# A change to a kernel

A Trainium2 kernel in raw Bass. Each change is traced through the code before it is run; then its result is given, and at the end why.

## The inputs

From the reference program:

~~~python
kernel_name = 'mk_sandwich_d1_jaxref_r8_6a6fe5'
~~~

The reference program's inputs, by name, type and shape:

~~~text
L0_attn_x: float32 [4, 512, 128]
L0_attn_w_qkv: float32 [384, 128]
L0_attn_w_out: float32 [128, 128]
L0_ffn_router_w: float32 [128, 8]
L0_ffn_w1: float32 [8, 128, 128]
L0_ffn_w2: float32 [8, 128, 128]
L0_ffn_shared_gate_up: float32 [128, 256]
L0_ffn_shared_down: float32 [128, 128]
L0_ffn_shared_gate_w: float32 [128, 1]
~~~

## The kernel

This version passes the check below. Parts that the changes do not touch are left out, as marked.

~~~python
import math
from contextlib import ExitStack
import concourse.bass as bass
from concourse import mybir
F32 = mybir.dt.float32
F32R = mybir.dt.float32r
U32 = mybir.dt.uint32
ACT = mybir.ActivationFunctionType
ALU = mybir.AluOpType
AX = mybir.AxisListType
P = 128
B, T, D = 4, 512, 128
NT = T // P
H, HD = 16, 8
G = 4
HG = H // G
KEYS = 64
KB = NT * KEYS
SNAKE = 23
E = 8
RC = E + 2
VW = 32
QSCALE = float(HD) ** -0.5
EPS = 1e-5
MROW = 96
C_ID, C_SEL = 0, P
C_HM = C_SEL + G * 8 * 32
C_ONE = C_HM + HG
C_VM = C_ONE + G * HG
C_VB = C_VM + 2
C_IO = C_VB + VW
C_END = C_IO + E
def snake_parts():
    rows = T // SNAKE
    return rows - rows % 2, rows * SNAKE
def hidden_bank(n):
    return 4 + n % 2 if n < E + 2 else (2, 4, 3)[(n - E - 2) % 3]
def output_bank(m):
    return (3, 0)[m % 2] if m < E + 1 else 5 + (m - E - 1) % 3
def scalar_k(k):
    return k in (-1, 1, 3, 5)
def weighted(m, tiles=NT):
    b, k = m // (E + 1), m % (E + 1) - 1
    mine = [j for j in range(-1, E) if scalar_k(j) == scalar_k(k)]
    return "yb" if scalar_k(k) else "ya", NT * (len(mine) * b + mine.index(k)) + tiles
def sh_count(n):
    b, k = divmod(n, E + 2)
    return (E + 1) * (b - 1) + (1 if k <= 1 else k)
def program(nc, x, w_qkv, w_out, router_w, w1, w2, gate_up, down, gate_w, consts, out):
    rows, tail = snake_parts()
    with ExitStack() as ctx:
        def sb(name, shape, dt=F32):
            return ctx.enter_context(nc.sbuf_tensor(name, shape, dt))
        def sem(name):
            return ctx.enter_context(nc.semaphore(name))
        cst = sb("cst", [P, C_END])
        sel = sb("sel", [P, G, 8, 32], F32R)
        X = sb("X", [P, B, NT, D])
        XN = sb("XN", [P, 2, NT, D])
# ... lines 60 to 72 left out
        Qs = sb("Qs", [P, 2, G, T], F32R)
# ... lines 74 to 82 left out
        Y = sb("Y", [P, NT, D])
        O = sb("O", [P, 2, NT, D])
        oT = sb("oT", [P, T])
        TR = sb("TR", [P, B, NT, D])
        X3 = sb("X3", [P, NT, D])
        XH = sb("XH", [P, B, T], F32R)
        XL = sb("XL", [P, B, T], F32R)
        w1n = sb("w1n", [P, E, D])
        w1h = sb("w1h", [P, E, D], F32R)
# ... lines 92 to 105 left out
        FO = XN
        LG = sb("LG", [P, B, NT, RC])
        DL = sb("DL", [P, B, NT, E + 1])
        EX = sb("EX", [P, B, NT, E + 1])
        EZ = sb("EZ", [P, B, NT])
        PB = sb("PB", [P, B, NT, E])
        M8 = sb("M8", [P, B, NT, 8])
        I8 = sb("I8", [P, B, NT, 8], U32)
        EQ = sb("EQ", [P, B, 2, NT, E])
        CW = sb("CW", [P, B, NT, E])
        nmx = sb("nmx", [P, B, 3, NT])
        SG = sb("SG", [P, B, NT])
        mh = sb("mh", [P, B, NT])
        ST = sb("ST", [P, 4, B, NT, 6])
        MV = sb("MV", [P, 4, B, NT, 2])
        VE = sb("VE", [P, 4, B, NT])
        RS = sb("RS", [P, 4, B, NT])
        NM = sb("NM", [P, 4, B, NT])
        nhalf = sb("nhalf", [P, NT])
        warm = sb("warm", [P, 1])
        base = sb("base", [P, NT, E + 1])
        ps = [ctx.enter_context(nc.psum_tensor(f"bank{i}", [P, 512], F32)) for i in range(8)]
        S1, S2 = ps[0:2], ps[2:4]
        PA, PBk = ps[4], ps[5]
        PC, PD = ps[6], ps[7]
        names = ("ld_cst ld_wqkv ld_wout ld_w1 ld_w2 ld_gu ld_dwn ld_rw "
                 "selr kones vones mzero nhalf_set base_set wT woT_ps wTh wTl woTr "
                 "w1hs w1ls guhs guls rwhs rwls rwz "
                 "xn xT_ps xh xl qc xk qh ql kc kh kl v_ps vb qs_ps qs ks_ps ks kb_d kb_p "
                 "s1 mx mq mT_ps mev s2 ex pv avc at rd on oT_ps oTs y tr x3n x3T_ps x3h x3l rt lg "
                 "nx dl ez sm rs8 pb m8 i8 eq eqs cw z1 sg "
                 "yc h th_s sh0 sh hp ys ya yb pa fa f1 f2 mh_s step").split()
        S = {n: sem(n) for n in names}
        ld_x = [sem(f"ld_x{b}") for b in range(B)]
        st, ag, ve, pw, nm = ([sem(f"{n}{k}") for k in range(4)] for n in ("st", "ag", "ve", "pw", "nm"))
        stored = [sem(f"stored{b}") for b in range(B)]
        ld_id, kdma = sem("ld_id"), sem("kdma")
        ident = cst[:, C_ID:C_ID + P]
        x_v = x.rearrange("b (t p) d -> b p t d", p=P)
        out_v = out.rearrange("b (t p) d -> b p t d", p=P)
        def bank(t, n, w=P):
            return t[:, 0:n * w].rearrange("p (n w) -> p n w", n=n)
        def y_bank(b):
            return PA if b + 1 < B - 1 else S1[0]
        def x3_bank(b):
            return PA if b + 2 < B - 1 else S1[1]
        def s2_bank(n):
            return n % 2 if n < 8 * (B - 1) else 0
        def snake(src, dst):
            s = src[:, 0:rows * SNAKE].rearrange("p (r two c) -> p r two c", two=2, c=SNAKE)
            d = dst[:, 0:rows * SNAKE].rearrange("p (r two c) -> p r two c", two=2, c=SNAKE)
            return [(s[:, :, 0], d[:, :, 0]), (s[:, :, 1, ::-1], d[:, :, 1]), (src[:, tail:T], dst[:, tail:T])]
        def wait_weighted(engine, m):
            name, value = weighted(m)
            engine.wait_ge(S[name], value)
        block = ctx.enter_context(nc.Block())
        @block.sync
        def _(sp):
# ... lines 164 to 171 left out
            sp.dma_start(gun[:], gate_up.rearrange("d (c f) -> d c f", c=2)).then_inc(S["ld_gu"], 16)
            sp.dma_start(w1n[:], w1.rearrange("e d f -> d e f")).then_inc(S["ld_w1"], 16)
            sp.dma_start(w2n[:], w2.rearrange("e f d -> f e d")).then_inc(S["ld_w2"], 16)
            sp.dma_start(dwn[:], down).then_inc(S["ld_dwn"], 16)
            sp.wait_ge(S["kones"], 1)
            for u in range(2):
                for s in range(NT):
                    sp.dma_start(Kb[MROW:P, u, :, s].bitcast(F32), kone[MROW:P].bitcast(F32)).then_inc(kdma, 16)
            for b in range(B):
                sp.wait_ge(S["f2"], NT * (b + 1))
# ... lines 182 to 185 left out
        def _(pool):
# ... lines 187 to 191 left out
            def w_low(lo, full, hi, hs_, n, signal):
                pool.wait_ge(hs_, n)
                nc.gpsimd.tensor_tensor(lo, full, hi.bitcast(F32), ALU.subtract).then_inc(signal, 1)
            def k_blocks(b):
                pool.wait_ge(S["ld_cst"], 16)
                pool.wait_ge(S["ks"], 2 * b + 2)
                if b >= 2:
                    pool.wait_ge(S["s2"], 8 * (b - 1))
                shape = [MROW, NT, HG, KEYS]
                for g in (2, 3):
                    rows_ = Ks[0:MROW, g].bitcast(F32).rearrange("p (s k) -> p s k", s=NT)
                    nc.gpsimd.tensor_tensor(
                        Kb[0:MROW, b % 2, g], rows_.unsqueeze(2).to_broadcast(shape),
                        cst[0:MROW, C_HM:C_HM + HG].unsqueeze(1).unsqueeze(3).to_broadcast(shape),
                        ALU.mult).then_inc(S["kb_p"], 1)
            def key_columns(b):
                if b >= 1:
                    pool.wait_ge(S["v_ps"], b)
                for to, src, done in ((xkh, xTh, "xh"), (xkl, xTl, "xl")):
                    pool.wait_ge(S[done], 3 * (b + 1))
                    nc.gpsimd.tensor_copy(
                        to[:].rearrange("p s (two k) -> p s two k", two=2),
                        src[:, 0:T:2].rearrange("p (s k) -> p s k", s=NT).unsqueeze(2)
                        .to_broadcast([P, NT, 2, KEYS])).then_inc(S["xk"], 1)
            def router_exp(b):
                pool.wait_ge(S["base_set"], 2)
                pool.wait_ge(S["dl"], 2 * (b + 1))
                nc.gpsimd.tensor_tensor(EX[:, b], base[:], DL[:, b], ALU.pow).then_inc(S["ez"], 2)
            def powers(k, b, n=1):
                pool.wait_ge(ve[k], b + n)
                if k == 0 and b == 0:
                    pool.wait_ge(S["nhalf_set"], 1)
                for c in range(b, b + n):
                    nc.gpsimd.tensor_tensor(RS[:, k, c], VE[:, k, c], nhalf[:], ALU.pow).then_inc(pw[k], 1)
# ... lines 226 to 235 left out
            def add_weighted(b):
                for j in (1, 2):
                    pool.wait_ge(S["yb"], weighted((E + 1) * b + 2 * j + 2)[1])
                    if j == 2:
                        pool.wait_ge(S["pa"], 2 * b + 1)
                    nc.gpsimd.tensor_tensor(Tm[:, 0], Tm[:, 0], Tm[:, j], ALU.add).then_inc(S["pa"], 1)
# ... lines 242 to 263 left out
        def _(pe):
            mm, tp = nc.tensor.matmul, nc.tensor.transpose
            def weights_T():
                pe.wait_ge(ld_id, 16)
                pe.wait_ge(S["ld_wqkv"], 16)
                for c in range(3):
                    i = tp(PC[:, c * P:(c + 1) * P], wqkv_n[:, c], ident)
                i.then_inc(S["wT"], 1)
                pe.wait_ge(S["ld_wout"], 16)
                tp(PD[:, 0:P], wout_n[:], ident).then_inc(S["woT_ps"], 1)
            def x_T(b):
                if b >= 1:
                    pe.wait_ge(S["qs"], G * b - 1)
                if b >= 3:
                    pe.wait_ge(S["yc"], b - 2)
                for t in range(NT):
                    pe.wait_ge(S["xn"], NT * b + t + 1)
                    i = tp(PA[:, t * P:(t + 1) * P], XN[:, b % 2, t], ident)
                i.then_inc(S["xT_ps"], 1)
            def split3(out_, wh, wl, vh, vl):
                mm(out_, wh, vh, start=True, stop=False)
                mm(out_, wl, vh, start=False, stop=False)
                return mm(out_, wh, vl, start=False, stop=True)
            def qkv(b):
                pe.wait_ge(S["xh"], 3 * (b + 1))
                pe.wait_ge(S["xl"], 3 * (b + 1))
                if b == 0:
                    pe.wait_ge(S["wTh"], 1)
                    pe.wait_ge(S["wTl"], 1)
                else:
                    pe.wait_ge(S["vb"], NT * b)
                split3(PBk[:], wqkvh[:, 0], wqkvl[:, 0], xTh[:], xTl[:]).then_inc(S["qc"], 1)
                split3(PA[:, 0:KB], wqkvh[:, 1], wqkvl[:, 1], xTh[:, 0:T:2], xTl[:, 0:T:2]).then_inc(S["kc"], 1)
            def select_k(b):
                if b == 0:
                    pe.wait_ge(S["selr"], 1)
                pe.wait_ge(S["kh"], b + 1)
                pe.wait_ge(S["kl"], b + 1)
                for half in range(2):
                    if half == 1:
                        pe.wait_ge(S["qh"], b + 1)
                        pe.wait_ge(S["ql"], b + 1)
                    for g in (0, 1):
                        o = (PA, PBk)[half][0:MROW, g * KB:(g + 1) * KB]
                        mm(o, sel[:, 2 * half + g, 4:7], kch[:], start=True, stop=False)
                        i = mm(o, sel[:, 2 * half + g, 5:8], kcl[:], start=False, stop=True)
                    i.then_inc(S["ks_ps"], 1)
            def select_q(b, g):
                if g < 2:
                    pe.wait_ge(S["ks"], 2 * b + g + 1)
                else:
                    pe.wait_ge(S["qs"], G * b + g - 1)
                o = (PA, PBk)[g % 2][0:MROW, :]
                mm(o, sel[:, g, 0:3], qch[:], start=True, stop=False)
                mm(o, sel[:, g, 2:5], qcl[:], start=False, stop=True).then_inc(S["qs_ps"], 1)
            def values(b):
                pe.wait_ge(S["qs"], G * b + G)
                pe.wait_ge(S["xk"], 2 * b + 2)
                for s in range(NT):
                    o = PBk[:, s * P:(s + 1) * P]
                    mm(o, xkh[:, s], wqkvh[:, 2], start=True, stop=False)
                    mm(o, xkh[:, s], wqkvl[:, 2], start=False, stop=False)
                    i = mm(o, xkl[:, s], wqkvh[:, 2], start=False, stop=True)
                i.then_inc(S["v_ps"], 1)
            def scores_q(b, s):
                for half in range(2):
                    n = (b * NT + s) * 2 + half
                    if half == 0:
                        pe.wait_ge(S["qs"], G * (b + 1))
                        pe.wait_ge(S["kb_d"], HG * (b + 1))
                    else:
                        pe.wait_ge(S["kb_p"], 2 * (b + 1))
                    if n >= 2:
                        pe.wait_ge(S["mx"], n - 1)
                    for j in range(2):
                        g = 2 * half + j
                        i = mm(S1[n % 2][:, j * 256:(j + 1) * 256], Qs[0:MROW, b % 2, g, s * P:(s + 1) * P],
                               Kb[0:MROW, b % 2, g, s], start=True, stop=True)
                    i.then_inc(S["s1"], 1)
            def max_T(b):
                pe.wait_ge(S["mq"], 2 * (b + 1))
                if b >= 1:
                    pe.wait_ge(S["avc"], NT * b)
                for s in range(NT):
                    i = tp(PC[:, s * P:(s + 1) * P], Mq[:, b % 2, s].bitcast(F32), ident)
                i.then_inc(S["mT_ps"], 1)
            def scores_k(b, s, halves=(0, 1)):
                for half in halves:
                    n = (b * NT + s) * 2 + half
                    pe.wait_ge(S["mev"], 2 * b + half + 1)
                    if b == 0 and s == 0 and half == 0:
                        pe.wait_ge(kdma, 16 * 2 * NT)
                    if n >= 2:
                        pe.wait_ge(S["ex"], n if b == B - 1 else n - 1)
                    for j in range(4):
                        g, pr = 2 * half + j // 2, j % 2
                        i = mm(S2[s2_bank(n)][:, j * P:(j + 1) * P],
                               Kb[:, b % 2, g, s, 2 * pr:2 * pr + 2],
                               Qs[:, b % 2, g, s * P:(s + 1) * P], start=True, stop=True)
                    i.then_inc(S["s2"], 1)
            def attend(b, s):
                if s == 0:
                    pe.wait_ge(S["mev"], 2 * b + 2)
                if NT * b + s >= 1:
                    pe.wait_ge(S["avc"], NT * b + s)
                pe.wait_ge(S["vb"], NT * (b + 1))
                pe.wait_ge(S["vones"], 2)
                for half in range(2):
                    n = (b * NT + s) * 2 + half
                    pe.wait_ge(S["ex"], n + 1)
                    for j in range(4):
                        i = mm(PC[j * VW:(j + 1) * VW, (s % 2) * 2 * P + half * P:(s % 2) * 2 * P + (half + 1) * P],
                               Vb[:, b % 2, s, half * 4 + j], Pr[:, n % 4, j], start=True, stop=True)
                i.then_inc(S["pv"], 1)
            def attend_T(b, s):
                pe.wait_ge(S["avc"], NT * b + s + 1)
                if s == 0 and b >= 1:
                    pe.wait_ge(S["oTs"], b)
                if s == 2:
                    pe.wait_ge(S["on"], 2 * b + 1)
                for half in range(2):
                    c = (s % 2) * 2 * P + half * P
                    i = tp(PD[:, c:c + P], AVs[:, s % 2, half * P:(half + 1) * P], ident)
                i.then_inc(S["at"], 1)
            def output_T(b):
                pe.wait_ge(S["on"], 2 * (b + 1))
                for s in range(NT):
                    i = tp(PD[:, s * P:(s + 1) * P], O[:, b % 2, s], ident)
                i.then_inc(S["oT_ps"], 1)
            def project(b):
                pe.wait_ge(S["oTs"], b + 1)
                if b < B - 2:
                    pe.wait_ge(S["qs"], G * (b + 3))
                elif b < B - 1:
                    pe.wait_ge(S["mx"], 8 * B)
                else:
                    wait_weighted(pe, E - 1)
                for s in range(NT):
                    i = mm(y_bank(b)[:, s * P:(s + 1) * P], oT[:, s * P:(s + 1) * P], woT[:], start=True, stop=True)
                i.then_inc(S["y"], 1)
            def moe_in(b):
                pe.wait_ge(S["x3n"], NT * (b + 1))
                if b < B - 3:
                    pe.wait_ge(S["yc"], b + 2)
                else:
                    pe.wait_ge(S["mx"], 8 * B)
                for s in range(NT):
                    i = tp(x3_bank(b)[:, s * P:(s + 1) * P], X3[:, s], ident)
                i.then_inc(S["x3T_ps"], 1)
            def router(b):
                pe.wait_ge(S["x3h"], b + 1)
                pe.wait_ge(S["x3l"], b + 1)
                pe.wait_ge(S["rwhs"], 1)
                pe.wait_ge(S["rwls"], 1)
                for s in range(NT):
                    xh, xl = XH[:, b, s * P:(s + 1) * P], XL[:, b, s * P:(s + 1) * P]
                    o = x3_bank(b)[:, s * RC:(s + 1) * RC]
                    mm(o, xh, rwh[:], start=True, stop=False)
                    mm(o, xh, rwl[:], start=False, stop=False)
                    i = mm(o, xl, rwh[:], start=False, stop=True)
                i.then_inc(S["rt"], 1)
            weights_T()
            x_T(0)
            qkv(0)
            select_k(0)
            for g in range(G):
                select_q(0, g)
            scores_q(0, 0)
            x_T(1)
            values(0)
            scores_q(0, 1)
            qkv(1)
            scores_q(0, 2)
            select_k(1)
            scores_q(0, 3)
            for i in range(B - 1):
                p1 = i + 2 < B
                select_q(i + 1, 0)
                max_T(i)
                for g in range(1, G):
                    select_q(i + 1, g)
                if i >= 1:
                    output_T(i - 1)
                scores_k(i, 0)
                scores_q(i + 1, 0)
                if i >= 1:
                    project(i - 1)
                scores_k(i, 1)
                attend(i, 0)
                scores_q(i + 1, 1)
                if i >= 2:
                    moe_in(i - 2)
                values(i + 1)
# ... lines 457 to 470 left out
                if p1:
                    select_k(i + 2)
                attend_T(i, 2)
                attend(i, 3)
                attend_T(i, 3)
            def hidden(n, wh, wl, b):
                if b == 0:
                    if n == 0:
                        pe.wait_ge(S["vb"], NT * B)
                        pe.wait_ge(S["qs"], G * B)
                        pe.wait_ge(S["yc"], B - 2)
                        pe.wait_ge(S["lg"], B - 3)
                    elif n >= 2:
                        pe.wait_ge(S["sh0"], max(1, n - 2))
                        if n == 3:
                            pe.wait_ge(S["hp"], 1)
                elif n < E + 5:
                    if n == E + 2:
                        pe.wait_ge(S["ex"], 8 * B)
                    elif n == E + 3:
                        pe.wait_ge(S["sh0"], E)
# ... lines 492 to 499 left out
            def outputs(n, lhs, w):
                if n < E + 1:
                    if n == 0:
                        pe.wait_ge(S["ex"], 8 * (B - 1))
                    elif n == 1:
                        pe.wait_ge(S["yc"], B - 1)
                    else:
                        wait_weighted(pe, n - 2)
                elif n < E + 4:
                    pe.wait_ge(*((S["sh0"], E + 1), (S["avc"], NT * B), (S["oTs"], B))[n - E - 1])
                else:
                    wait_weighted(pe, n - 3)
# ... lines 512 to 514 left out
            def gate(b):
                hidden((E + 2) * b, guh[:, 0], gul[:, 0], b)
            def up(b):
                hidden((E + 2) * b + 1, guh[:, 1], gul[:, 1], b)
            def expert_h(b, e):
                hidden((E + 2) * b + 2 + e, w1h[:, e], w1l[:, e], b)
            def shared_o(b):
                pe.wait_ge(S["hp"], b + 1)
                outputs((E + 1) * b, (hs0 if b == 0 else hs)[:, 3], dwn[:])
            def expert_o(b, e):
                if b == 0:
                    pe.wait_ge(S["sh0"], e + 2)
                else:
                    pe.wait_ge(S["sh"], (E + 1) * (b - 1) + e + 2)
                outputs((E + 1) * b + 1 + e, (hs0 if b == 0 else hs)[:, e % 3], w2n[:, e])
# ... lines 530 to 596 left out
        def _(act):
            A = nc.scalar.activation
            act.dma_start(X[:, 0], x_v[0]).then_inc(ld_x[0], 16)
            act.dma_start(cst[:, 0:P], consts[:, 0:P]).then_inc(ld_id, 16)
            def normalise_x(b):
                act.wait_ge(nm[0], b + 1)
                act.wait_ge(ld_x[b], 16)
                if b >= 2:
                    act.wait_ge(S["xT_ps"], b - 1)
                for t in range(NT):
                    A(XN[:, b % 2, t], X[:, b, t], ACT.Identity, scale=RS[:, 0, b, t:t + 1],
                      bias=NM[:, 0, b, t:t + 1]).then_inc(S["xn"], 1)
            def x_high(b):
                act.wait_ge(S["xT_ps"], b + 1)
                if b >= 1:
                    act.wait_ge(S["kc"], b)
                    act.wait_ge(S["xk"], 2 * b)
                for s_, d_ in snake(PA, xTh):
                    A(d_, s_, ACT.Copy).then_inc(S["xh"], 1)
            def max_rows(b, half):
                act.wait_ge(S["mT_ps"], b + 1)
                src = PC[MROW:P, 0:T].unsqueeze(1).to_broadcast([P - MROW, 2, T])
                if b >= 2:
                    act.wait_ge(S["s2"], 8 * (b - 1))
                A(Qs[MROW:P, b % 2, 2 * half:2 * half + 2], src, ACT.Copy).then_inc(S["mev"], 1)
            def qk_high(b):
                act.wait_ge(S["qc"], b + 1)
                if b >= 1:
                    act.wait_ge(S["qs_ps"], G * b)
                A(qch[:], PBk[:], ACT.Copy, scale=QSCALE).then_inc(S["qh"], 1)
                act.wait_ge(S["kc"], b + 1)
                if b >= 1:
                    act.wait_ge(S["ks_ps"], 2 * b)
                A(kch[:], PA[:, 0:KB], ACT.Copy).then_inc(S["kh"], 1)
            def o_copy(b):
                act.wait_ge(S["oT_ps"], b + 1)
                if b >= 1:
                    act.wait_ge(S["y"], b)
                A(oT[:], PD[:], ACT.Copy).then_inc(S["oTs"], 1)
            def y_copy(b):
                act.wait_ge(S["y"], b + 1)
                if b >= 1:
                    act.wait_ge(S["tr"], NT * b)
                A(Y[:], bank(y_bank(b), NT), ACT.Copy).then_inc(S["yc"], 1)
            def q_rows(b, g):
                if b >= 2:
                    act.wait_ge(S["s2"], 8 * (b - 1))
                act.wait_ge(S["qs_ps"], G * b + g + 1)
                A(Qs[0:MROW, b % 2, g], (PA, PBk)[g % 2][0:MROW, :], ACT.Copy).then_inc(S["qs"], 1)
            def k_rows(b, half):
                act.wait_ge(S["ks_ps"], 2 * b + half + 1)
                if b >= 1:
                    act.wait_ge(*((S["kb_d"], HG * b) if half == 0 else (S["kb_p"], 2 * b)))
                A(Ks[0:MROW, 2 * half:2 * half + 2], (PA, PBk)[half][0:MROW, :].rearrange(
                    "p (g n) -> p g n", g=2), ACT.Copy).then_inc(S["ks"], 1)
            def attended(b, s):
                n = NT * b + s
                act.wait_ge(S["pv"], n + 1)
                if n >= 2:
                    act.wait_ge(S["at"], n - 1)
                A(AVs[:, s % 2], PC[:, (s % 2) * 2 * P:(s % 2 + 1) * 2 * P], ACT.Copy).then_inc(S["avc"], 1)
            def exps(b, s, halves=(0, 1)):
                for half in halves:
                    n = (b * NT + s) * 2 + half
                    act.wait_ge(S["s2"], n + 1)
                    if n >= 4:
                        act.wait_ge(S["pv"], (n - 4) // 2 + 1)
                    A(Pr[:, n % 4], bank(S2[s2_bank(n)], 4), ACT.Exp).then_inc(S["ex"], 1)
            def normalise_3(b):
                act.wait_ge(nm[2], b + 1)
                if b >= 1:
                    act.wait_ge(S["x3T_ps"], b)
                for t in range(NT):
                    A(X3[:, t], TR[:, b, t], ACT.Identity, scale=RS[:, 2, b, t:t + 1],
                      bias=NM[:, 2, b, t:t + 1]).then_inc(S["x3n"], 1)
            def x3_high(b):
                act.wait_ge(S["x3T_ps"], b + 1)
                A(XH[:, b], x3_bank(b)[:], ACT.Copy).then_inc(S["x3h"], 1)
            def router_exp(b):
                act.wait_ge(S["dl"], 2 * (b + 1))
                A(EX[:, b, :, 0:E], DL[:, b, :, 0:E], ACT.Exp).then_inc(S["ez"], 1)
                A(EX[:, b, :, E:E + 1], DL[:, b, :, E:E + 1], ACT.Exp, scale=-1.0).then_inc(S["ez"], 1)
# ... lines 679 to 681 left out
            act.wait_ge(S["wT"], 1)
            A(wqkvh[:], bank(PC, 3), ACT.Copy).then_inc(S["wTh"], 1)
            x_high(0)
            act.wait_ge(S["woT_ps"], 1)
            A(woT[:], PD[:, 0:P], ACT.Copy).then_inc(S["woTr"], 1)
            act.wait_ge(S["ld_cst"], 16)
            A(kone[MROW:P], cst[MROW:P, C_ONE:C_ONE + G * HG].rearrange("p (g h) -> p g h", g=G).unsqueeze(3)
              .to_broadcast([P - MROW, G, HG, KEYS]), ACT.Copy).then_inc(S["kones"], 1)
            qk_high(0)
            k_rows(0, 0)
            k_rows(0, 1)
            for g in range(G):
                q_rows(0, g)
            normalise_x(1)
            x_high(1)
            act.wait_ge(S["ld_rw"], 32)
            act.wait_ge(S["rwz"], 1)
            A(rwh[:], rwn[:], ACT.Copy).then_inc(S["rwhs"], 1)
            act.wait_ge(S["ld_gu"], 16)
            A(guh[:], gun[:], ACT.Copy).then_inc(S["guhs"], 1)
            qk_high(1)
            k_rows(1, 0)
            k_rows(1, 1)
            normalise_x(2)
            for i in range(B - 1):
                p1 = i + 2 < B
                q_rows(i + 1, 0)
                max_rows(i, 0)
                max_rows(i, 1)
                for g in range(1, G):
                    q_rows(i + 1, g)
                if i >= 1:
                    o_copy(i - 1)
                exps(i, 0)
                if i >= 1:
                    y_copy(i - 1)
                exps(i, 1)
                attended(i, 0)
                if i >= 2:
# ... lines 721 to 730 left out
                attended(i, 2)
                if p1:
                    k_rows(i + 2, 0)
                    k_rows(i + 2, 1)
                attended(i, 3)
                if i >= 2:
                    router_exp(i - 2)
                if i + 3 < B:
                    normalise_x(i + 3)
                if i == 0:
                    act.wait_ge(S["ld_w1"], 16)
                    A(w1h[:], w1n[:], ACT.Copy).then_inc(S["w1hs"], 1)
            def tanh(k):
                n, m = (0, 0) if k < 0 else (k + 2, k + 1)
                act.wait_ge(S["h"], n + 1)
                if m == 0:
                    act.wait_ge(S["s2"], 8 * (B - 1))
                if m >= 2:
                    act.wait_ge(S["sh0"], m - 1)
                A(th[:, m % 2], ps[hidden_bank(n)][:], ACT.Tanh, scale=0.5).then_inc(S["th_s"], 1)
            def silu(b, k):
                n = (E + 2) * b + (0 if k < 0 else k + 2)
                act.wait_ge(S["h"], n + 1)
                if b == 1 and k < 3:
                    act.wait_ge(S["pv"], NT * B)
                elif k < 0:
                    act.wait_ge(S["ys"], (E + 1) * (b - 1) + 1)
# ... lines 758 to 763 left out
            def weight(b, k):
                n = (E + 1) * b + k + 1
                act.wait_ge(S["ys"], n + 1)
                if k < 0:
                    act.wait_ge(S["sg"], b + 1)
                    act.wait_ge(S["tr"], NT * (b + 1))
                else:
                    act.wait_ge(S["cw"], b + 1)
                    if b >= 1:
                        act.wait_ge(S["fa"], b)
                for t in range(NT):
                    A(acc[:, b, t] if k < 0 else Tm[:, k // 2, t], ps[output_bank(n)][:, t * P:(t + 1) * P], ACT.Copy,
                      scale=SG[:, b, t:t + 1] if k < 0 else CW[:, b, t, k:k + 1]).then_inc(S["yb"], 1)
            def finish_out(b):
                act.wait_ge(S["mh_s"], 2 * (b + 1))
                if b >= 2:
                    act.wait_ge(stored[b - 2], 16)
                for t in range(NT):
                    act.wait_ge(S["f1"], NT * b + t + 1)
                    A(FO[:, b % 2, t], acc[:, b, t], ACT.Identity, bias=mh[:, b, t:t + 1]).then_inc(S["f2"], 1)
            i = B - 1
            max_rows(i, 0)
            max_rows(i, 1)
            tanh(-1)
            o_copy(i - 1)
            exps(i, 0, (0,))
            x3_high(i - 2)
            y_copy(i - 1)
            exps(i, 0, (1,))
            tanh(0)
            exps(i, 1)
            tanh(1)
# ... lines 796 to 832 left out
        def _(dve):
            V = nc.vector
            steps = [0]
            def link(ins):
                steps[0] += 1
                ins.then_inc(S["step"], 1)
                dve.wait_ge(S["step"], steps[0])
            def stats(k, b, tiles):
                for t in range(NT):
                    V.bn_stats(ST[:, k, b, t], tiles[t]).then_inc(st[k], 1)
                for t in range(NT):
                    dve.wait_ge(st[k], NT * b + t + 1)
                    V.bn_aggr(MV[:, k, b, t], ST[:, k, b, t]).then_inc(ag[k], 1)
                dve.wait_ge(ag[k], NT * (b + 1))
                V.tensor_scalar(VE[:, k, b], MV[:, k, b, :, 1], EPS, None, ALU.add).then_inc(ve[k], 1)
            def neg_mean(k, b):
                dve.wait_ge(pw[k], b + 1)
                V.scalar_tensor_tensor(out=NM[:, k, b], in0=MV[:, k, b, :, 0], scalar=-1.0, in1=RS[:, k, b],
                                       op0=ALU.mult, op1=ALU.mult).then_inc(nm[k], 1)
            def stats_x(b):
                dve.wait_ge(ld_x[b], 16)
                stats(0, b, [X[:, b, t] for t in range(NT)])
            def x_low(b):
                dve.wait_ge(S["xh"], 3 * (b + 1))
                if b >= 1:
                    dve.wait_ge(S["kc"], b)
                    dve.wait_ge(S["xk"], 2 * b)
                for (s_, d_), (_, h_) in zip(snake(PA, xTl), snake(PA, xTh)):
                    V.tensor_tensor(d_, s_, h_.bitcast(F32), ALU.subtract).then_inc(S["xl"], 1)
            def qk_low(b):
                dve.wait_ge(S["qh"], b + 1)
                V.scalar_tensor_tensor(out=qcl[:], in0=PBk[:], scalar=QSCALE, in1=qch[:].bitcast(F32),
                                       op0=ALU.mult, op1=ALU.subtract).then_inc(S["ql"], 1)
                dve.wait_ge(S["kh"], b + 1)
                V.tensor_tensor(kcl[:], PA[:, 0:KB], kch[:].bitcast(F32), ALU.subtract).then_inc(S["kl"], 1)
            def v_blocks(b):
                dve.wait_ge(S["v_ps"], b + 1)
                if b >= 2:
                    dve.wait_ge(S["pv"], NT * (b - 1))
                m = cst[:, C_VM:C_VM + 2].unsqueeze(1).unsqueeze(3).to_broadcast([P, 8, 2, HD])
                for s in range(NT):
                    o = Vb[:, b % 2, s, :, 0:2 * HD].rearrange("p j (two c) -> p j two c", two=2)
                    v = PBk[:, s * P:(s + 1) * P].rearrange("p (j two c) -> p j two c", two=2, c=HD)
                    V.tensor_tensor(o, v, m, ALU.mult).then_inc(S["vb"], 1)
            def k_blocks(b):
                dve.wait_ge(S["ks"], 2 * b + 1)
                if b >= 2:
                    dve.wait_ge(S["s2"], 8 * (b - 1))
                for h in range(HG):
                    V.tensor_scalar(Kb[0:MROW, b % 2, 0:2, :, h].rearrange("p g s k -> p (g s) k"),
                                    Ks[0:MROW, 0:2].bitcast(F32).rearrange("p g (s k) -> p (g s) k", k=KEYS),
                                    cst[0:MROW, C_HM + h:C_HM + h + 1], None, ALU.mult).then_inc(S["kb_d"], 1)
            def maxima(b, s):
                for half in range(2):
                    n = (b * NT + s) * 2 + half
                    dve.wait_ge(S["s1"], n + 1)
                    V.tensor_reduce(negm[:, b % 2, s, 8 * half:8 * half + 8], bank(S1[n % 2], 8, KEYS), AX.X,
                                    ALU.max, negate=True).then_inc(S["mx"], 1)
            def max_split(b):
                dve.wait_ge(S["mx"], 8 * (b + 1))
                if b == 0:
                    dve.wait_ge(S["mzero"], 1)
                V.tensor_copy(Mq[:, b % 2, :, MROW:MROW + H], negm[:, b % 2]).then_inc(S["mq"], 1)
                dve.wait_ge(S["mq"], 2 * b + 1)
                V.tensor_tensor(Mq[:, b % 2, :, MROW + H:P], negm[:, b % 2],
                                Mq[:, b % 2, :, MROW:MROW + H].bitcast(F32), ALU.subtract).then_inc(S["mq"], 1)
            def divide(b, c):
                dve.wait_ge(S["at"], NT * b + 2 * c + 2)
                o = PD[:].rearrange("p (j w) -> p j w", w=VW)
                V.reciprocal(rden[:, b % 2, c], o[:, :, 2 * HD:2 * HD + 2]).then_inc(S["rd"], 1)
                dve.wait_ge(S["rd"], 2 * b + c + 1)
                V.tensor_tensor(O[:, b % 2, 2 * c:2 * c + 2].rearrange("p s (j two d) -> p (s j) two d", two=2, d=HD),
                                o[:, :, 0:2 * HD].rearrange("p j (two d) -> p j two d", two=2),
                                rden[:, b % 2, c].unsqueeze(3).to_broadcast([P, H, 2, HD]),
                                ALU.mult).then_inc(S["on"], 1)
            def residual(b):
                dve.wait_ge(S["yc"], b + 1)
                stats(1, b, [Y[:, t] for t in range(NT)])
            def residual2(b):
                neg_mean(1, b)
                for t in range(NT):
                    V.scalar_tensor_tensor(out=TR[:, b, t], in0=Y[:, t], scalar=RS[:, 1, b, t:t + 1],
                                           in1=X[:, b, t], op0=ALU.mult, op1=ALU.add).then_inc(S["tr"], 1)
                dve.wait_ge(S["tr"], NT * (b + 1))
                stats(2, b, [TR[:, b, t] for t in range(NT)])
            def x3_low(b):
                dve.wait_ge(S["x3h"], b + 1)
                V.tensor_tensor(XL[:, b], x3_bank(b)[:], XH[:, b].bitcast(F32), ALU.subtract).then_inc(S["x3l"], 1)
            def route(b):
                dve.wait_ge(S["rt"], b + 1)
                V.tensor_copy(LG[:, b], bank(x3_bank(b), NT, RC)).then_inc(S["lg"], 1)
                dve.wait_ge(S["lg"], b + 1)
                V.tensor_reduce(nmx[:, b, 0], LG[:, b, :, 0:E], AX.X, ALU.max, negate=True).then_inc(S["nx"], 1)
                dve.wait_ge(S["nx"], b + 1)
                V.tensor_tensor(DL[:, b, :, 0:E], LG[:, b, :, 0:E], nmx[:, b, 0].unsqueeze(2).to_broadcast([P, NT, E]),
                                ALU.add).then_inc(S["dl"], 1)
                V.tensor_copy(DL[:, b, :, E:E + 1], LG[:, b, :, E:E + 1]).then_inc(S["dl"], 1)
            def route2(b):
                def wide(a):
                    return a.unsqueeze(2).to_broadcast([P, NT, E])
                dve.wait_ge(S["ez"], 2 * (b + 1))
                V.tensor_scalar(EZ[:, b], EX[:, b, :, E], 1.0, None, ALU.add).then_inc(S["sm"], 1)
                link(V.tensor_reduce(nmx[:, b, 1], EX[:, b, :, 0:E], AX.X, ALU.add))
                dve.wait_ge(S["sm"], b + 1)
                V.reciprocal(SG[:, b], EZ[:, b]).then_inc(S["sg"], 1)
                link(V.reciprocal(nmx[:, b, 2], nmx[:, b, 1]))
                V.tensor_tensor(PB[:, b], EX[:, b, :, 0:E], wide(nmx[:, b, 2]), ALU.mult).then_inc(S["pb"], 1)
                dve.wait_ge(S["pb"], b + 1)
                for t in range(NT):
                    V.max(M8[:, b, t], PB[:, b, t]).then_inc(S["m8"], 1)
                for t in range(NT):
                    dve.wait_ge(S["m8"], NT * b + t + 1)
                    V.max_index(I8[:, b, t], M8[:, b, t], PB[:, b, t]).then_inc(S["i8"], 1)
                dve.wait_ge(S["i8"], NT * (b + 1))
                iota = cst[:, C_IO:C_IO + E].unsqueeze(1).to_broadcast([P, NT, E])
                for j in range(2):
                    V.tensor_tensor(EQ[:, b, j], iota, wide(I8[:, b, :, j]), ALU.is_equal).then_inc(S["eq"], 1)
                dve.wait_ge(S["eq"], 2 * (b + 1))
                link(V.tensor_tensor(EQ[:, b, 0], EQ[:, b, 0], EQ[:, b, 1], ALU.add))
                V.scalar_tensor_tensor(out=CW[:, b], in0=EQ[:, b, 0], scalar=0.5 if b == 0 else 1.0, in1=PB[:, b],
                                       op0=ALU.mult, op1=ALU.mult).then_inc(S["cw"], 1)
# ... lines 954 to 956 left out
            dve.wait_ge(S["wTh"], 1)
            V.tensor_tensor(wqkvl[:], bank(PC, 3), wqkvh[:].bitcast(F32), ALU.subtract).then_inc(S["wTl"], 1)
            x_low(0)
            neg_mean(0, 1)
            dve.wait_ge(S["ld_cst"], 16)
            V.tensor_copy(sel[:].rearrange("p g b c -> p (g b c)"), cst[:, C_SEL:C_HM]).then_inc(S["selr"], 1)
            qk_low(0)
            for u in range(2):
                V.tensor_copy(Vb[:, u].rearrange("p s j c -> p (s j) c"), cst[:, C_VB:C_VB + VW].unsqueeze(1)
                              .to_broadcast([P, NT * H // 2, VW])).then_inc(S["vones"], 1)
            k_blocks(0)
            stats_x(2)
            maxima(0, 0)
            neg_mean(0, 2)
            x_low(1)
            dve.wait_ge(S["vones"], 2)
            v_blocks(0)
            maxima(0, 1)
            qk_low(1)
            maxima(0, 2)
            stats_x(3)
            maxima(0, 3)
            max_split(0)
            k_blocks(1)
            neg_mean(0, 3)
            for i in range(B - 1):
                p1 = i + 2 < B
                maxima(i + 1, 0)
                maxima(i + 1, 1)
                if i >= 1:
                    residual(i - 1)
                v_blocks(i + 1)
                if i >= 2:
                    x3_low(i - 2)
                if p1:
                    x_low(i + 2)
                maxima(i + 1, 2)
# ... lines 994 to 998 left out
                if i >= 2:
                    route(i - 2)
                if i >= 1:
                    neg_mean(2, i - 1)
                maxima(i + 1, 3)
                max_split(i + 1)
                if p1:
                    k_blocks(i + 2)
                divide(i, 1)
                if i >= 2:
                    route2(i - 2)
            def accumulate(b, k):
                n = (E + 1) * b + k + 1
                dve.wait_ge(S["ys"], n + 1)
                if k == 0:
                    dve.wait_ge(S["cw"], b + 1)
                if k == E - 1:
                    dve.wait_ge(S["fa"], b + 1)
                for t in range(NT):
                    if k < E - 1:
                        name, value = weighted(n - (2 if k in (2, 4, 6) else 1), t + 1)
                        dve.wait_ge(S[name], value)
                    V.scalar_tensor_tensor(out=acc[:, b, t], in0=ps[output_bank(n)][:, t * P:(t + 1) * P],
                                           scalar=CW[:, b, t, k:k + 1], in1=acc[:, b, t],
                                           op0=ALU.mult, op1=ALU.add).then_inc(S["ya"], 1)
            def add_other(b):
                dve.wait_ge(S["pa"], 2 * (b + 1))
                dve.wait_ge(S["ya"], weighted((E + 1) * b + E - 1)[1])
                V.tensor_tensor(acc[:, b], acc[:, b], Tm[:, 0], ALU.add).then_inc(S["fa"], 1)
            def norm_out(b):
                dve.wait_ge(S["ya"], weighted((E + 1) * b + E)[1])
                stats(3, b, [acc[:, b, t] for t in range(NT)])
            def finish(b):
                dve.wait_ge(pw[3], b + 1)
                V.tensor_tensor(mh[:, b], MV[:, 3, b, :, 0], RS[:, 3, b], ALU.mult).then_inc(S["mh_s"], 1)
                for t in range(NT):
                    V.scalar_tensor_tensor(out=acc[:, b, t], in0=acc[:, b, t], scalar=RS[:, 3, b, t:t + 1],
                                           in1=TR[:, b, t], op0=ALU.mult, op1=ALU.add).then_inc(S["f1"], 1)
                    if t == 0:
                        dve.wait_ge(S["mh_s"], 2 * b + 1)
                        V.tensor_tensor(mh[:, b], NM[:, 1, b], mh[:, b], ALU.subtract).then_inc(S["mh_s"], 1)
            def silu_0(k):
                n, m = (0, 0) if k < 0 else (k + 2, k + 1)
                dve.wait_ge(S["th_s"], m + 1)
                if k >= 3:
                    dve.wait_ge(S["ys"], k - 1)
                V.scalar_tensor_tensor(out=hs0[:, k % 3 if k >= 0 else 3], in0=th[:, m % 2], scalar=1.0,
                                       in1=ps[hidden_bank(n)][:], op0=ALU.add, op1=ALU.mult).then_inc(S["sh0"], 1)
            def gated(b):
                n = (E + 2) * b + 1
                dve.wait_ge(S["h"], n + 1)
                if b == 0:
                    dve.wait_ge(S["sh0"], 1)
                else:
                    dve.wait_ge(S["sh"], (E + 1) * (b - 1) + 1)
                h_ = (hs0 if b == 0 else hs)[:, 3]
                V.scalar_tensor_tensor(out=h_, in0=h_, scalar=0.5 if b == 0 else 1.0, in1=ps[hidden_bank(n)][:],
                                       op0=ALU.mult, op1=ALU.mult).then_inc(S["hp"], 1)
            i = B - 1
            silu_0(-1)
            x3_low(i - 2)
            gated(0)
            residual(i - 1)
            silu_0(0)
            residual2(i - 1)
            silu_0(1)
            route(i - 2)
            accumulate(0, 0)
            silu_0(2)
            neg_mean(2, i - 1)
            divide(i, 0)
            silu_0(3)
            accumulate(0, 2)
            route2(i - 2)
            silu_0(4)
            divide(i, 1)
# ... lines 1075 to 1124 left out
        half = (p // KEYS == j).astype(np.float32)
# ... lines 1126 to 1129 left out
_INS = ["L0_attn_x", "L0_attn_w_qkv", "L0_attn_w_out", "L0_ffn_router_w", "L0_ffn_w1", "L0_ffn_w2",
        "L0_ffn_shared_gate_up", "L0_ffn_shared_down", "L0_ffn_shared_gate_w"]
def kernel(**inputs):
# ... lines 1133 to 1138 left out
    for n, a in named:
        arrays[f"in_{n}"] = a
        args.append(nc.dram_tensor(f"in_{n}", a.shape, mybir.dt.from_np(a.dtype), kind="ExternalInput").ap())
    out = nc.dram_tensor("out", (B, T, D), F32, kind="ExternalOutput").ap()
# ... lines 1143 to 1146 left out
~~~

## The check

Each version is built for the chip and then run in the instruction-level simulator with its race detector on. The run must end, and the outputs must be finite and agree with the reference within bounds. A version can fail by a data race, a semaphore race, a deadlock, NaN or inf, wrong values, a read of memory that it has not written, or a refusal by the build. The simulator fills memory that was never written with NaN and refuses most reads of bytes that still belong to an earlier tile. The race detector takes semaphore waits and drains, with what follows from them, as order. Queue order serves between TensorE's matmuls and transposes, except in the row-tile case below; on another engine it does not order a compute instruction's write after an earlier compute instruction's read, whatever the distance. It also counts as data races, when nothing orders them, two engines on one PSUM bank and 32-partition quadrant, reads included; two matmuls from different row tiles of one tiling mode into one bank and quadrant; and two Pool instructions in which different Q7 cores both read or both write the same 16 partitions, the cores being counted from each operand's start partition. A wait on an engine's compute instruction covers its earlier compute instructions. Most reads of SBUF or PSUM bytes last written under another tensor's name are refused, padding included.

## Change 1, to the kernel above

~~~diff
--- before.py
+++ after.py
@@ -131,8 +131,8 @@
         names = ("ld_cst ld_wqkv ld_wout ld_w1 ld_w2 ld_gu ld_dwn ld_rw "
                  "selr kones vones mzero nhalf_set base_set wT woT_ps wTh wTl woTr "
                  "w1hs w1ls guhs guls rwhs rwls rwz "
-                 "xn xT_ps xh xl qc xk qh ql kc kh kl v_ps vb qs_ps qs ks_ps ks kb_d kb_p "
-                 "s1 mx mq mT_ps mev s2 ex pv avc at rd on oT_ps oTs y tr x3n x3T_ps x3h x3l rt lg "
+                 "xn xT_ps xh xl qc xk qh ql kc kh kl v_ps vb qs_ps qs_a qs_d ks_ps ks kb_d kb_p "
+                 "s1 mx mq mT_ps mev_a mev_d s2 ex pv avc at rd on oT_ps oTs y tr x3n x3T_ps x3h x3l rt lg "
                  "nx dl ez sm rs8 pb m8 i8 eq eqs cw z1 sg "
                  "yc h th_s sh0 sh hp ys ya yb pa fa f1 f2 mh_s step").split()
         S = {n: sem(n) for n in names}
@@ -273,7 +273,7 @@
                 tp(PD[:, 0:P], wout_n[:], ident).then_inc(S["woT_ps"], 1)
             def x_T(b):
                 if b >= 1:
-                    pe.wait_ge(S["qs"], G * b - 1)
+                    pe.wait_ge(S["qs_a"], 3 * b)
                 if b >= 3:
                     pe.wait_ge(S["yc"], b - 2)
                 for t in range(NT):
@@ -312,12 +312,12 @@
                 if g < 2:
                     pe.wait_ge(S["ks"], 2 * b + g + 1)
                 else:
-                    pe.wait_ge(S["qs"], G * b + g - 1)
+                    pe.wait_ge(S["qs_a"], 3 * b + g - 1)
                 o = (PA, PBk)[g % 2][0:MROW, :]
                 mm(o, sel[:, g, 0:3], qch[:], start=True, stop=False)
                 mm(o, sel[:, g, 2:5], qcl[:], start=False, stop=True).then_inc(S["qs_ps"], 1)
             def values(b):
-                pe.wait_ge(S["qs"], G * b + G)
+                pe.wait_ge(S["qs_d"], b + 1)
                 pe.wait_ge(S["xk"], 2 * b + 2)
                 for s in range(NT):
                     o = PBk[:, s * P:(s + 1) * P]
@@ -329,9 +329,11 @@
                 for half in range(2):
                     n = (b * NT + s) * 2 + half
                     if half == 0:
-                        pe.wait_ge(S["qs"], G * (b + 1))
+                        pe.wait_ge(S["qs_a"], 3 * b + 2)
                         pe.wait_ge(S["kb_d"], HG * (b + 1))
                     else:
+                        pe.wait_ge(S["qs_a"], 3 * b + 3)
+                        pe.wait_ge(S["qs_d"], b + 1)
                         pe.wait_ge(S["kb_p"], 2 * (b + 1))
                     if n >= 2:
                         pe.wait_ge(S["mx"], n - 1)
@@ -350,7 +352,7 @@
             def scores_k(b, s, halves=(0, 1)):
                 for half in halves:
                     n = (b * NT + s) * 2 + half
-                    pe.wait_ge(S["mev"], 2 * b + half + 1)
+                    pe.wait_ge(S[("mev_a", "mev_d")[half]], b + 1)
                     if b == 0 and s == 0 and half == 0:
                         pe.wait_ge(kdma, 16 * 2 * NT)
                     if n >= 2:
@@ -363,7 +365,8 @@
                     i.then_inc(S["s2"], 1)
             def attend(b, s):
                 if s == 0:
-                    pe.wait_ge(S["mev"], 2 * b + 2)
+                    pe.wait_ge(S["mev_a"], b + 1)
+                    pe.wait_ge(S["mev_d"], b + 1)
                 if NT * b + s >= 1:
                     pe.wait_ge(S["avc"], NT * b + s)
                 pe.wait_ge(S["vb"], NT * (b + 1))
@@ -393,7 +396,7 @@
             def project(b):
                 pe.wait_ge(S["oTs"], b + 1)
                 if b < B - 2:
-                    pe.wait_ge(S["qs"], G * (b + 3))
+                    pe.wait_ge(S["qs_a"], 3 * (b + 3))
                 elif b < B - 1:
                     pe.wait_ge(S["mx"], 8 * B)
                 else:
@@ -438,12 +441,13 @@
             scores_q(0, 3)
             for i in range(B - 1):
                 p1 = i + 2 < B
+                max_T(i)
                 select_q(i + 1, 0)
-                max_T(i)
-                for g in range(1, G):
-                    select_q(i + 1, g)
+                select_q(i + 1, 1)
                 if i >= 1:
                     output_T(i - 1)
+                select_q(i + 1, 2)
+                select_q(i + 1, 3)
                 scores_k(i, 0)
                 scores_q(i + 1, 0)
                 if i >= 1:
@@ -477,7 +481,7 @@
                 if b == 0:
                     if n == 0:
                         pe.wait_ge(S["vb"], NT * B)
-                        pe.wait_ge(S["qs"], G * B)
+                        pe.wait_ge(S["qs_a"], 3 * B)
                         pe.wait_ge(S["yc"], B - 2)
                         pe.wait_ge(S["lg"], B - 3)
                     elif n >= 2:
@@ -613,12 +617,12 @@
                     act.wait_ge(S["xk"], 2 * b)
                 for s_, d_ in snake(PA, xTh):
                     A(d_, s_, ACT.Copy).then_inc(S["xh"], 1)
-            def max_rows(b, half):
+            def max_rows(b):
                 act.wait_ge(S["mT_ps"], b + 1)
                 src = PC[MROW:P, 0:T].unsqueeze(1).to_broadcast([P - MROW, 2, T])
                 if b >= 2:
                     act.wait_ge(S["s2"], 8 * (b - 1))
-                A(Qs[MROW:P, b % 2, 2 * half:2 * half + 2], src, ACT.Copy).then_inc(S["mev"], 1)
+                A(Qs[MROW:P, b % 2, 0:2], src, ACT.Copy).then_inc(S["mev_a"], 1)
             def qk_high(b):
                 act.wait_ge(S["qc"], b + 1)
                 if b >= 1:
@@ -642,7 +646,7 @@
                 if b >= 2:
                     act.wait_ge(S["s2"], 8 * (b - 1))
                 act.wait_ge(S["qs_ps"], G * b + g + 1)
-                A(Qs[0:MROW, b % 2, g], (PA, PBk)[g % 2][0:MROW, :], ACT.Copy).then_inc(S["qs"], 1)
+                A(Qs[0:MROW, b % 2, g], (PA, PBk)[g % 2][0:MROW, :], ACT.Copy).then_inc(S["qs_a"], 1)
             def k_rows(b, half):
                 act.wait_ge(S["ks_ps"], 2 * b + half + 1)
                 if b >= 1:
@@ -690,7 +694,7 @@
             qk_high(0)
             k_rows(0, 0)
             k_rows(0, 1)
-            for g in range(G):
+            for g in range(G - 1):
                 q_rows(0, g)
             normalise_x(1)
             x_high(1)
@@ -702,13 +706,13 @@
             qk_high(1)
             k_rows(1, 0)
             k_rows(1, 1)
+            act.wait_ge(S["ld_w1"], 16)
+            A(w1h[:], w1n[:], ACT.Copy).then_inc(S["w1hs"], 1)
             normalise_x(2)
             for i in range(B - 1):
                 p1 = i + 2 < B
-                q_rows(i + 1, 0)
-                max_rows(i, 0)
-                max_rows(i, 1)
-                for g in range(1, G):
+                max_rows(i)
+                for g in range(G - 1):
                     q_rows(i + 1, g)
                 if i >= 1:
                     o_copy(i - 1)
@@ -737,9 +741,6 @@
                     router_exp(i - 2)
                 if i + 3 < B:
                     normalise_x(i + 3)
-                if i == 0:
-                    act.wait_ge(S["ld_w1"], 16)
-                    A(w1h[:], w1n[:], ACT.Copy).then_inc(S["w1hs"], 1)
             def tanh(k):
                 n, m = (0, 0) if k < 0 else (k + 2, k + 1)
                 act.wait_ge(S["h"], n + 1)
@@ -782,8 +783,7 @@
                     act.wait_ge(S["f1"], NT * b + t + 1)
                     A(FO[:, b % 2, t], acc[:, b, t], ACT.Identity, bias=mh[:, b, t:t + 1]).then_inc(S["f2"], 1)
             i = B - 1
-            max_rows(i, 0)
-            max_rows(i, 1)
+            max_rows(i)
             tanh(-1)
             o_copy(i - 1)
             exps(i, 0, (0,))
@@ -882,6 +882,17 @@
                     V.tensor_scalar(Kb[0:MROW, b % 2, 0:2, :, h].rearrange("p g s k -> p (g s) k"),
                                     Ks[0:MROW, 0:2].bitcast(F32).rearrange("p g (s k) -> p (g s) k", k=KEYS),
                                     cst[0:MROW, C_HM + h:C_HM + h + 1], None, ALU.mult).then_inc(S["kb_d"], 1)
+            def max_rows(b):
+                dve.wait_ge(S["mT_ps"], b + 1)
+                if b >= 2:
+                    dve.wait_ge(S["s2"], 8 * (b - 1))
+                V.tensor_copy(Qs[MROW:P, b % 2, 2:4], PC[MROW:P, 0:T].unsqueeze(1)
+                              .to_broadcast([P - MROW, 2, T])).then_inc(S["mev_d"], 1)
+            def q_rows(b):
+                if b >= 2:
+                    dve.wait_ge(S["s2"], 8 * (b - 1))
+                dve.wait_ge(S["qs_ps"], G * b + G)
+                V.tensor_copy(Qs[0:MROW, b % 2, G - 1], PBk[0:MROW, :]).then_inc(S["qs_d"], 1)
             def maxima(b, s):
                 for half in range(2):
                     n = (b * NT + s) * 2 + half
@@ -966,6 +977,7 @@
                               .to_broadcast([P, NT * H // 2, VW])).then_inc(S["vones"], 1)
             k_blocks(0)
             stats_x(2)
+            q_rows(0)
             maxima(0, 0)
             neg_mean(0, 2)
             x_low(1)
@@ -981,6 +993,8 @@
             neg_mean(0, 3)
             for i in range(B - 1):
                 p1 = i + 2 < B
+                max_rows(i)
+                q_rows(i + 1)
                 maxima(i + 1, 0)
                 maxima(i + 1, 1)
                 if i >= 1:
@@ -1005,8 +1019,6 @@
                 if p1:
                     k_blocks(i + 2)
                 divide(i, 1)
-                if i >= 2:
-                    route2(i - 2)
             def accumulate(b, k):
                 n = (E + 1) * b + k + 1
                 dve.wait_ge(S["ys"], n + 1)
@@ -1055,9 +1067,11 @@
                 V.scalar_tensor_tensor(out=h_, in0=h_, scalar=0.5 if b == 0 else 1.0, in1=ps[hidden_bank(n)][:],
                                        op0=ALU.mult, op1=ALU.mult).then_inc(S["hp"], 1)
             i = B - 1
+            max_rows(i)
             silu_0(-1)
             x3_low(i - 2)
             gated(0)
+            route2(i - 3)
             residual(i - 1)
             silu_0(0)
             residual2(i - 1)
~~~

### Trace

1. The hunks, in order.
- Semaphores: `qs` becomes `qs_a`, `qs_d`; `mev` becomes `mev_a`, `mev_d`.
- PE `x_T`, `select_q`, `values`, `scores_q`, `scores_k`, `attend`, `project`, `hidden`: thresholds recounted at 3 per batch on `qs_a` and 1 on `qs_d`, `mev_a` and `mev_d`.
- PE loop: `max_T(i)` goes first; `output_T(i - 1)` sits between `select_q` 1 and 2.
- ACT `max_rows(b)`: only `Qs[MROW:P, b % 2, 0:2]` from PC (bank 6). ACT `q_rows` runs for g = 0..2. The `w1h` copy moves before `normalise_x(2)`.
- DVE gains `max_rows(b)`, which writes `Qs[MROW:P, b % 2, 2:4]` from PC, and `q_rows(b)`, which writes `Qs[0:MROW, b % 2, 3]` from PBk (bank 5).
- DVE `route2(i - 2)` leaves the loop; `route2(i - 3)` appears in the tail.

2. Counts on `qs_a`. ACT increments once each for g = 0, 1, 2, so batch b ends at 3b+3.
- `select_q(0, 2)` waits for 1: g = 0 has been read out of PA. `select_q(0, 3)` waits for 2: g = 1 has been read out of PBk. For b = 1 these are 4 and 5, and for b = 3 they are 10 and 11.
- `x_T(1)` waits for 3: g = 2, the last PA reader, is done.
- `values(b)` rewrites PBk and waits `qs_d` b+1, the last PBk reader. That read in turn waits `qs_ps` G*b+4, and `select_q(b, 3)` had waited for ACT's g = 1 read.
- `project(0)` waits for 9, which is the PA read of g = 2 in batch 2; `project(1)` for 12, that of batch 3.

The counts agree with the banks.

3. Do the scores read unwritten Qs rows? `scores_q` half 0 reads g = 0, 1 and waits 3b+2. Half 1 reads g = 2, 3 and waits 3b+3 and `qs_d` b+1. `scores_k` half 0 adds rows 96..127 of g = 0, 1 under `mev_a` b+1; half 1 adds g = 2, 3 under `mev_d` b+1. Every byte has a writer and a wait.

4. Overwriting Qs: slot b % 2 was last read by `scores_k(b - 2, ...)`. Both new DVE functions wait `s2` >= 8*(b-1) for b >= 2: 8 at b = 2, 16 at b = 3. Batch b-2 ends at 8*(b-1), so the slot is free. Closed.

5. Legality: a `V.tensor_copy` from fp32 PSUM to an F32R SBUF buffer has one PSUM input and an SBUF output. The memories are allowed to VectorE, and `sel` is already produced by a fp32-to-F32R `V.tensor_copy`. Start partitions 0 and 96 are quadrant starts.

6. Does the new order deadlock?
- Opening: DVE `q_rows(0)` waits `qs_ps` 4. PE needs `ks` 1 and 2 and `qs_a` 1 and 2, all from ACT, whose work there does not wait on the new DVE read. `values(0)` then gets `qs_d` 1.
- i = 0: `max_T(0)` needs `mq` 2 from `max_split(0)`, before the loop on DVE. ACT and DVE `max_rows(0)` then see `mT_ps` 1. `select_q(1, 0..3)` needs `ks` 3, 4 and `qs_a` 4, 5, from ACT `k_rows(1, ...)` and `q_rows(1, 0)`, `q_rows(1, 1)`. DVE `q_rows(1)` sees `qs_ps` 8.
- i = 1: `output_T(0)` needs `on` 2 from `divide(0, 1)`, issued at the end of DVE's previous trip.
- i = 2: the `s2` thresholds are 8, already reached in batch 0.

No cycle shows.

7. The `w1h` move: ACT waits `ld_w1` 16. The load is issued on SP before SP's `kones` wait, so it does not depend on this point in ACT's queue.

8. The `route2` move: the loop call ran only at i = 2, for b = 0. The tail has i = 3, so `route2(i - 3)` is again b = 0. It precedes `accumulate(0, 0)`, which waits `cw` 1, and `route2(i - 2)` for b = 1 comes later. `link` counts in execution order, so its numbering holds.

9. `hidden` at n = 0 drops DVE's share of the old count. It still waits `vb` NT*B; the last `vb` comes from `v_blocks(3)`, after DVE `q_rows(3)` on the same engine, and a wait covers earlier instructions there. Closed.

10. Is PC safe while it is shared? For the next PE write, `attend(b, 0)` waits `mev_a` b+1 and `mev_d` b+1, so both reads are over. The question that remains is the two readers against each other. ACT has `act.wait_ge(S["mT_ps"], b + 1)` and then reads `PC[MROW:P, 0:T]`. DVE has `dve.wait_ge(S["mT_ps"], b + 1)` and then reads the same `PC[MROW:P, 0:T]`.

That is one bank, 6, and one quadrant, partitions 96..127. The Trainium skill's PSUM page states that ScalarE reading and VectorE reading one bank and quadrant at once raises `PSUM_COLLISION`, reads included, and the check counts this as a data race.

11. Does anything order these two reads at b = 0? ACT increments `mev_a` and DVE `mev_d`, and only PE waits on them. For ACT's read to follow DVE's, ACT would need a wait fed by DVE `max_rows(0)` or later before its own read; its only wait there is `mT_ps` 1, raised by PE after `mq` 2, before DVE's read.

In the other direction, DVE waits only `mT_ps` 1 before its read. Its preceding `neg_mean(0, 3)` waits `pw[0]` 4, which reaches back to earlier statistics and not to ACT's read after `mT_ps` 1. Neither precedes the other: both are released by the same PE increment.

12. Later batches: at b = 1 nothing is added. At b = 2 and 3 both sides add only `s2` 8 or 16, already raised by PE from earlier batches. `max_rows(3)` in the two tails has the same form. In the earlier version ACT alone read these rows, so splitting the halves between engines created the overlap; the destinations differ, the source does not.

13. Weighing: the recounted waits, slots, writers and issue order all close. The two PC reads stay unordered at every batch, on every schedule, and are first met at b = 0 in the main loop, before any output. No NaN, deadlock or build refusal comes ahead of it in the printed lines. The forecast is a data race, as a PSUM bank conflict between ScalarE and VectorE on bank 6, partitions 96..127.

Verdict before the run: it fails with a data race (chance of passing: 4 in 100).

### Result

The version failed with a data race.

~~~text
PsumBankConflict: PSUM bank conflict (core 0): DVE READ(bank6) and the earlier Activation READ(bank6) both use PSUM bank 6, partitions 96-127, and nothing orders them: the earlier instruction is Activation instruction #39 and engine DVE is only synchronized with Activation instructions through #33.
Prior Instruction I-1682 : ACT Activation wait:S[mT_ps]>=1 out=[dt.float32r@Qs_set+393216:[[4096, 32], [1, 1024]]] in=[dt.float32@bank6_set+49152:[[512, 32], [0, 2], [1, 512]], 0, 1, 0] func=ActivationFunctionType.Copy  update:S[mev_a]++1
Current Instruction I-2343 : DVE TensorCopy wait:S[mT_ps]>=1 out=[dt.float32r@Qs_set+394240:[[4096, 32], [1, 1024]]] in=[dt.float32@bank6_set+49152:[[512, 32], [0, 2], [1, 512]]]  update:S[mev_d]++1
~~~

## Trying a fix

Steps 10 and 11 found it: the message's I-1682 (ACT, `mev_a`) and I-2343 (DVE, `mev_d`) are the two `max_rows(0)`, both released by `mT_ps` 1. One read must wait for the other; ACT goes first, because its call depends on nothing DVE does afterwards.

~~~diff
--- before.py
+++ after.py
@@ -885,4 +885,5 @@
             def max_rows(b):
                 dve.wait_ge(S["mT_ps"], b + 1)
+                dve.wait_ge(S["mev_a"], b + 1)
                 if b >= 2:
                     dve.wait_ge(S["s2"], 8 * (b - 1))
~~~

ACT raises `mev_a` once per batch, so b + 1 means that its read of bank 6 for batch b is over. The same line covers the tail's `max_rows(3)`. The new risk is a cycle: ACT's `max_rows(b)` needs only `mT_ps` and `s2`, and its earlier calls need DVE work queued before the DVE call, so none shows. A later fault hidden by this first one, or one in left-out lines, remains possible. Chance of passing: 85 in 100.

The patched version passed the check.

The run confirms the one added wait: the message is gone and the check ends clean, in the simulator only, since the patched version was not run on a chip. The patch cures the fault and keeps the split. It gives up the overlap of the two PC reads, which the bank rule forbids anyway, and it holds DVE's later calls behind ACT's read. DVE's own `mT_ps` wait is now implied by `mev_a`. A DVE-first order would be another place to mend; it was not run.

## Why change 1 failed

The deciding rule is in the check's text and on the Trainium skill's PSUM page: two engines on one bank and quadrant conflict, reads included. Before the change ACT alone made both copies from `PC`, so no second engine met it there.

A chip would be harmed when the reads overlap: the page measured ScalarE-read with VectorE-read raising `PSUM_COLLISION`, and colliding readers mostly got wrong data.

The trace in hindsight. Steps 10 and 11 decided it and hold. The message shows the pair at b = 0; the later batches of step 12 were not reported by the failing run.

Step 6 is false where it says "the `s2` thresholds are 8": at i = 2 `max_rows(2)` waits for 8*(2-1) = 8, but `q_rows(3)` waits for 8*(3-1) = 16, the end of batch 1. No cycle follows, since those scores belong to PE's trip i = 1.

The doubts on counts and deadlock are settled as far as the simulator goes by the patched version, which keeps every recounted wait and adds one on `mev_a`. Step 7 rests partly on omitted SP lines.

To carry over. When a copy out of PSUM is split between ScalarE and VectorE, check the shared source as well as the separate destinations: accesses by two engines to one bank and quadrant, reads included, must be ordered, by a wait between them or by what follows from other waits.
